# A change to a kernel

A Trainium2 kernel in Tile for eight cores. Each change is traced through the code before it is run; then its result is given, and at the end why.

## The inputs

From the reference program:

~~~python
kernel_name = 'mk_macaron_d1_jaxref_r8_2dfe1f'
_drawn_inputs = setup_float32
def setup_float32(seed: int=0):
    np.random.seed(seed)
    _w = jnp.asarray
    def _L0_attn_setup():
        import jax, jax.numpy as jnp
        import numpy as np
        HEADS = 16
        DIM_HEAD = 64
        SEG = 64
        THETA = 10000.0
        NEG_INF = -1e+30
        def _rotate_half(t):
            t2 = t.reshape(*t.shape[:-1], t.shape[-1] // 2, 2)
            return jnp.stack((-t2[..., 1], t2[..., 0]), axis=-1).reshape(t.shape)
        key = jax.random.key(0)
        ks = jax.random.split(key, 4)
        b, n, d = (2, 512, 128)
        dim_inner = HEADS * DIM_HEAD
        seq = jax.random.normal(ks[0], (b, n, d), dtype=jnp.float32)
        g_norm = jnp.ones((d,), dtype=jnp.float32)
        W_qkv = jax.random.normal(ks[1], (d, 3 * dim_inner), dtype=jnp.float32) * d ** (-0.5)
        W_out = jax.random.normal(ks[2], (dim_inner, d), dtype=jnp.float32) * dim_inner ** (-0.5)
        pm = jax.random.normal(ks[3], (2, HEADS, 16, DIM_HEAD), dtype=jnp.float32) * 0.02
        return {'seq': seq, 'g_norm': g_norm, 'W_qkv': W_qkv, 'W_out': W_out, 'pm': pm}
    _L0_attn_in = _L0_attn_setup()
    def _L0_ffn_setup():
        import jax, jax.numpy as jnp
        import numpy as np
        D_MODEL = 128
        N_EXPERTS = 8
        TOP_K = 2
        HIDDEN = 4 * D_MODEL
        key = jax.random.key(0)
        ks = jax.random.split(key, 6)
        B, S = (2, 256)
        x = jax.random.normal(ks[0], (B, S, D_MODEL), dtype=jnp.float32)
        shared_w1 = jax.random.normal(ks[1], (HIDDEN, D_MODEL), dtype=jnp.float32) * 0.02
        shared_w2 = jax.random.normal(ks[2], (D_MODEL, HIDDEN), dtype=jnp.float32) * 0.02
        experts_w1 = jax.random.normal(ks[3], (N_EXPERTS, HIDDEN, D_MODEL), dtype=jnp.float32) * 0.02
        experts_w2 = jax.random.normal(ks[4], (N_EXPERTS, D_MODEL, HIDDEN), dtype=jnp.float32) * 0.02
        gate_w = jax.random.normal(ks[5], (N_EXPERTS, D_MODEL), dtype=jnp.float32) * 0.02
        return {'x': x, 'shared_w1': shared_w1, 'shared_w2': shared_w2, 'experts_w1': experts_w1, 'experts_w2': experts_w2, 'gate_w': gate_w}
    _L0_ffn_in = _L0_ffn_setup()
    _d = {'L0_attn_seq': _L0_attn_in['seq'], 'L0_attn_g_norm': _L0_attn_in['g_norm'], 'L0_attn_W_qkv': _L0_attn_in['W_qkv'], 'L0_attn_W_out': _L0_attn_in['W_out'], 'L0_attn_pm': _L0_attn_in['pm'], 'L0_ffn_shared_w1': _L0_ffn_in['shared_w1'], 'L0_ffn_shared_w2': _L0_ffn_in['shared_w2'], 'L0_ffn_experts_w1': _L0_ffn_in['experts_w1'], 'L0_ffn_experts_w2': _L0_ffn_in['experts_w2'], 'L0_ffn_gate_w': _L0_ffn_in['gate_w']}
    _x0 = _d['L0_attn_seq']
    _d['L0_attn_seq'] = jax.random.normal(jax.random.fold_in(jax.random.key(0), 1), (8, 256, 128), dtype=_x0.dtype)
    del _x0
    return _d
def setup_float32(seed=0):
    import zlib
    import numpy as np
    out = dict(_drawn_inputs(seed))
    spreads = {'L0_attn_g_norm': (1.0, 0.2)}
    factors = {'L0_attn_pm': 31.897}
    for name, (base, spread) in spreads.items():
        noise = np.random.default_rng([zlib.crc32(name.encode()), seed]).standard_normal(out[name].shape)
        drawn = base * np.exp(spread * noise) if base else spread * noise
        out[name] = jnp.asarray(drawn.astype(out[name].dtype))
    for name, factor in factors.items():
        out[name] = (out[name] * factor).astype(out[name].dtype)
    return out
def setup_inputs():
    return {k: jnp.asarray(v).astype(jnp.bfloat16) for k, v in setup_float32(0).items()}
~~~

## The kernel

This version passes the check below.

~~~python
import numpy as np
import ml_dtypes
import concourse.bass as bass
import concourse.tile as tile
from concourse import mybir
BF = mybir.dt.bfloat16
F32 = mybir.dt.float32
AF = mybir.ActivationFunctionType
OP = mybir.AluOpType
AX = mybir.AxisListType
NEG = -1.0e30
BIG = 3.0e38
EPS_LN = 1e-5
EPS_RMS = float(np.finfo(np.float32).eps)
NWARM = 17
EPS_ATT = EPS_RMS * EPS_LN / (1.0 + EPS_RMS)
ALL = [list(range(8))]
def input_shard_spec():
    return {"L0_attn_seq": (("core_a", "core_b", "hbm"), None, None)}
def _consts():
    p = np.arange(128)
    c = p % 32
    t = np.arange(256)
    inv = 1.0 / (np.float32(10000.0) ** (np.arange(0, 64, 2, dtype=np.float32) / np.float32(64)))
    ang = t[None, :].astype(np.float32) * inv[c][:, None]
    cos, sin = np.cos(ang), np.sin(ang)
    i64 = np.arange(64)
    mask = np.where(i64[None, :] <= (p % 64)[:, None], 0.0, NEG)
    maskT = np.zeros((128, 64))
    maskT[64:] = np.where(i64[:, None] <= i64[None, :], 0.0, NEG)
    idd = np.concatenate([np.eye(64)] * 2)
    lsel = np.zeros((128, 4, 2, 64))
    psel = np.zeros((128, 2, 4, 16))
    dlt = np.zeros((128, 4))
    for seg in range(2):
        for h4 in range(4):
            for g in range(4):
                r = 16 * seg + h4 * 4 + g
                lsel[r, h4, seg] = -1.0
                psel[r, seg, h4] = -1.0
                dlt[r, g] = 1.0
    lsel[64:] = np.eye(64)[:, None, None, :]
    rt = np.zeros((128, 4, 64))
    rt[64:] = maskT[64:, None, :]
    hm = np.zeros((128, 8))
    sm = np.zeros((128, 2))
    for r in range(128):
        hm[r, r // 32] = 1.0
        hm[r, 4 + (r // 16) % 4] = 1.0
        sm[r, r // 64] = 1.0
    parts = [("ident", np.eye(128)), ("hm", hm), ("idd", idd), ("dlt", dlt), ("sm", sm), ("mask", mask), ("cos", cos), ("sin", sin),
             ("lsel", lsel.reshape(128, -1)), ("psel", psel.reshape(128, -1)), ("rt", rt.reshape(128, -1)), ("rt1", rt.reshape(128, -1))]
    off, o = {}, 0
    for n, a in parts:
        off[n] = (o, o + a.shape[1])
        o += a.shape[1]
    arr = np.concatenate([a for _, a in parts], axis=1).astype(ml_dtypes.bfloat16)
    return arr, off
def kernel(tc, ins, outs):
    nc = tc.nc
    with tc.tile_pool(name="w", bufs=1) as wp, tc.tile_pool(name="sb", bufs=1) as sb, \
            tc.tile_pool(name="wk", bufs=2) as wk:
        _body(nc, tc, ins, outs, wp, sb, wk)
def _body(nc, tc, ins, outs, wp, sb, wk):
    ps = {}
    def psum(h, y):
        if "cm" in ps:
            ps["cm"].__exit__(None, None, None)
            del ps["cm"]
        if h:
            ps["cm"] = tc.psum_pool(name=f"ps{h}", bufs=2, reuse_waits="tile")
            ps["p"], ps["h"], ps["y"] = ps["cm"].__enter__(), h, y
    def hps():
        return ps["p"].tile([128, 2, 512], F32, name="hps", tag="h", bufs=ps["h"])
    def yps(shape=(128, 512), dt=F32):
        return ps["p"].tile(list(shape), dt, name="yps", tag="y", bufs=ps["y"])
    arr, off = _consts()
    NA = off["hm"][1]
    cd = nc.inline_tensor(arr, name="kconst")
    xin = ins["L0_attn_seq"][0].rearrange("(c p) d -> p c d", p=128)
    xbf = sb.tile([128, 2, 128], BF, name="xbf")
    nc.sync.dma_start(out=xbf[:], in_=xin)
    warm = wp.tile([128, 256], BF, name="warm")
    nc.vector.memset(warm[:], 0.0)
    tiny = wp.tile([1, 8], F32, name="tiny")
    nc.scalar.activation(tiny[:, 0:1], warm[0:1, 0:1], AF.Silu)
    cst = wp.tile([128, arr.shape[1]], BF, name="cst")
    nc.scalar.dma_start(out=cst[:, 0:NA], in_=cd[:, 0:NA])
    def C(n, rows=slice(0, 128)):
        a, b = off[n]
        return cst[rows, a:b]
    ident = C("ident")
    gw = wp.tile([8, 128], BF, name="gw")
    nc.scalar.dma_start(out=gw[:], in_=ins["L0_ffn_gate_w"][:, :])
    pmk = wp.tile([16, 1024], BF, name="pmk")
    nc.scalar.dma_start(out=pmk[:].rearrange("p (h d) -> p h d", d=64), in_=ins["L0_attn_pm"][0].rearrange("h p d -> p h d"))
    s1n = wp.tile([128, 4, 128], BF, name="s1n")
    nc.scalar.dma_start(out=s1n[:], in_=ins["L0_ffn_shared_w1"].rearrange("(p c) d -> p c d", c=4))
    s2n = wp.tile([128, 512], BF, name="s2n")
    nc.scalar.dma_start(out=s2n[:], in_=ins["L0_ffn_shared_w2"][:, :])
    w1T, w2T = [], []
    w1d = ins["L0_ffn_experts_w1"].rearrange("e h d -> (e h) d")
    w2d = ins["L0_ffn_experts_w2"].rearrange("e d h -> (e d) h")
    gn = wp.tile([128, 1], BF, name="gn")
    pmv = wp.tile([128, 4, 64], BF, name="pmv")
    def pm_loads():
        for s in range(2):
            nc.gpsimd.dma_start(out=pmv[64 * s:64 * s + 64], in_=ins["L0_attn_pm"][1].rearrange("(g h) p d -> (h p) g d", h=4))
        nc.gpsimd.dma_start(out=gn[:], in_=ins["L0_attn_g_norm"].rearrange("(d o) -> d o", o=1))
    for lo, hi in ((0, 2), (2, 4), (4, 6), (6, 8)):
        n = hi - lo
        a = wp.tile([128, 1, 512 * n], BF, name=f"w1_{lo}")
        nc.sync.dma_start_transpose(out=a[:], in_=w1d[lo * 512:hi * 512, :])
        b = wp.tile([128, 4, 128 * n], BF, name=f"w2_{lo}")
        nc.sync.dma_start_transpose(out=b[:], in_=w2d[lo * 128:hi * 128, :])
        for r in range(n):
            w1T.append(lambda c, a=a, r=r: a[:, 0, r * 512 + c * 128: r * 512 + c * 128 + 128])
            w2T.append(lambda c, b=b, r=r: b[:, c, r * 128:(r + 1) * 128])
    sw1 = wp.tile([128, 4, 128], BF, name="sw1")
    sw2 = wp.tile([128, 4, 128], BF, name="sw2")
    w1T.append(lambda c: sw1[:, c, :])
    w2T.append(lambda c: sw2[:, c, :])
    wq = wp.tile([128, 3072], BF, name="wq")
    nc.sync.dma_start(out=wq[:, 0:2048], in_=ins["L0_attn_W_qkv"][:, 0:2048])
    nc.sync.dma_start(out=cst[:, NA:], in_=cd[:, NA:])
    nc.sync.dma_start(out=wq[:, 2048:3072], in_=ins["L0_attn_W_qkv"][:, 2048:3072])
    wo = wp.tile([128, 8, 128], BF, name="wo")
    nc.sync.dma_start(out=wo[:], in_=ins["L0_attn_W_out"].rearrange("(c p) d -> p c d", p=128))
    mhalf = wp.tile([128, 2], F32, name="mhalf")
    nc.gpsimd.memset(mhalf[:], -0.5)
    mv = wp.tile([128, 2, 8], F32, name="mv")
    nc.gpsimd.memset(mv[:], -BIG)
    lx = wp.tile([128, 2, 16], F32, name="lx")
    nc.gpsimd.memset(lx[:], -BIG)
    lsel, psel = C("lsel").rearrange("p (h j) -> p h j", j=128), C("psel")
    RT = [C(n).rearrange("p (g i) -> p g i", i=64) for n in ("rt", "rt1")]
    m2, vaug = [], []
    for T in range(2):
        c = wp.tile([128, 128], BF, name=f"m2_{T}")
        nc.gpsimd.memset(c[:], 0.0)
        m2.append(c)
        c = wp.tile([128, 16, 65], BF, name=f"vaug{T}")
        nc.gpsimd.memset(c[:, :, 64:65], 1.0)
        vaug.append(c)
    gwT = wp.tile([128, 8], BF, name="gwT")
    def ln_stats(xts, eps):
        n = len(xts)
        mvv = wk.tile([128, 2, 2], F32, name="bnag", tag="bnag")
        sts = []
        for xt in xts:
            st = wk.tile([128, 6], F32, name="bnst", tag="bnst")
            nc.vector.bn_stats(st[:], xt)
            sts.append(st)
        for i in range(n):
            nc.vector.bn_aggr(mvv[:, i], sts[i][:])
        rs = wk.tile([128, 2], F32, name="rs", tag="rs")
        nc.vector.tensor_scalar(mvv[:, 0:n, 1], mvv[:, 0:n, 1], scalar1=eps, scalar2=None, op0=OP.add)
        nc.gpsimd.tensor_tensor(rs[:, 0:n], mvv[:, 0:n, 1], mhalf[:, 0:n], OP.pow)
        return [(mvv[:, i], rs[:, i:i + 1]) for i in range(n)]
    def ln_xn(xt, mr):
        xn = wk.tile([128, 128], BF, name="xn", tag="xn")
        nc.vector.tensor_scalar(xn[:], xt, scalar1=mr[0][:, 0:1], scalar2=mr[1], op0=OP.subtract, op1=OP.mult)
        return xn
    def ln_tr(xn, big=False):
        if big:
            tp = hps()[:, 0, 0:64].bitcast(BF)
        else:
            tp = yps((128, 128), BF)[:]
        nc.tensor.transpose(tp, xn[:], ident)
        return tp
    def ln_evac(dst, tp, scale=None):
        if scale is None:
            nc.vector.tensor_copy(dst, tp)
        else:
            nc.vector.tensor_scalar(dst, tp, scalar1=scale, scalar2=None, op0=OP.mult)
    def gate_pe(xnTs):
        lp = yps()
        for i, x in enumerate(xnTs):
            nc.tensor.matmul(lp[:, i * 8:i * 8 + 8], x, gwT[:], start=True, stop=True, skip_group_check=True)
        return lp
    def gating(lp, Ts):
        n, t0 = len(Ts), Ts[0]
        L = lx[:, t0:t0 + n]
        nc.vector.tensor_copy(L[:, :, 0:8], lp[:, 0:8 * n].rearrange("p (n e) -> p n e", e=8))
        m8 = wk.tile([128, 2, 8], F32, name="m8", tag="m8")
        for i in range(n):
            nc.vector.max(m8[:, i], L[:, i, 0:8])
        nc.gpsimd.tensor_copy(mv[:, t0:t0 + n, 0:2], m8[:, 0:n, 0:2])
        d = wk.tile([128, 2], F32, name="gd", tag="gd")
        nc.gpsimd.tensor_tensor(d[:, 0:n], m8[:, 0:n, 0], m8[:, 0:n, 1], OP.subtract)
        w = wk.tile([128, 2, 8], F32, name="gw2", tag="gw2")
        for i in range(n):
            nc.gpsimd.tensor_scalar(w[:, i], L[:, i, 0:8], scalar1=m8[:, i, 0:1], scalar2=2.0, op0=OP.is_ge, op1=OP.mult)
        return L, m8, d, t0, n, w
    def gate_mid(a):
        L, m8, d, t0, n, w = a
        L2 = wk.tile([128, 2, 16], F32, name="L2", tag="L2")
        for i in range(n):
            nc.vector.match_replace(out=L2[:, i], in_to_replace=mv[:, t0 + i], in_values=L[:, i], imm_value=BIG)
        q = wk.tile([128, 2, 8], F32, name="gq", tag="gq")
        nc.gpsimd.tensor_scalar(q[:, 0:n], L2[:, 0:n, 0:8], scalar1=1.0e38, scalar2=0.25, op0=OP.is_ge, op1=OP.mult)
        return w, q, d, n
    def gate_th(a):
        w, q, d, n = a
        th = wk.tile([128, 2], F32, name="gp", tag="gp")
        nc.scalar.activation(th[:, 0:n], d[:, 0:n], AF.Tanh, scale=0.5)
        gt = wk.tile([128, 2, 8], F32, name="gt", tag="gt", bufs=3)
        for i in range(n):
            nc.gpsimd.tensor_scalar(gt[:, i], w[:, i], scalar1=-1.0, scalar2=th[:, i:i + 1], op0=OP.add, op1=OP.mult)
        nc.gpsimd.tensor_tensor(gt[:, 0:n], gt[:, 0:n], q[:, 0:n], OP.mult)
        nc.gpsimd.tensor_tensor(gt[:, 0:n], gt[:, 0:n], q[:, 0:n], OP.add)
        return gt
    GROUPS = [(0, 1), (2, 3), (8,), (4, 5), (6, 7)]
    def ffn_h(xnT, es):
        hp = hps()
        hv = hp[:].rearrange("p a (b t) -> p (a b) t", t=128)
        for k, e in enumerate(es):
            for c in range(4):
                nc.tensor.matmul(hv[:, k * 4 + c, :], w1T[e](c), xnT, start=True, stop=True)
        n = 4 * len(es)
        hs = wk.tile([128, 8, 128], BF, name="hs", tag="hs", bufs=4)
        nc.scalar.activation(hs[:, 0:n], hv[:, 0:n], AF.Silu)
        return hs
    def ffn_y(hs, es, gt, src, acc, last=None, defer=None):
        yp = yps()
        for k, e in enumerate(es):
            for c in range(4):
                nc.tensor.matmul(yp[:, k * 128:(k + 1) * 128], hs[:, k * 4 + c, :], w2T[e](c), start=(k == 0 and c == 0),
                                 stop=True, skip_group_check=True)
        def add():
            for k, e in enumerate(es):
                a = src if e == 0 else acc
                o = last if (last is not None and e == es[-1]) else acc
                nc.vector.scalar_tensor_tensor(o, yp[:, k * 128:(k + 1) * 128], 0.5 if e == 8 else gt[:, e:e + 1], a, op0=OP.mult, op1=OP.add)
        if defer is None:
            add()
        else:
            defer.append(add)
    hmf = wp.tile([128, 8], F32, name="hmf")
    gnf = wp.tile([128, 1], F32, name="gnf")
    pk = wp.tile([128, 4, 2, 16], BF, name="pk")
    pkb = wp.tile([128, 8, 4, 16], BF, name="pkb")
    pmvb = wp.tile([128, 4, 4, 65], BF, name="pmvb")
    QK = [wp.tile([128, 4, 4, 2, 80], BF, name=f"QK{T}") for T in range(2)]
    pkv = pk[:].rearrange("p g e k -> p (g e) k")
    def consts0():
        pps = yps()
        for g in range(4):
            for e in range(2):
                nc.tensor.matmul(pps[:, (g * 2 + e) * 16:(g * 2 + e) * 16 + 16], pmk[:, g * 256 + e: (g + 1) * 256: 2],
                                 C("ident", slice(0, 16))[:, 0:16], start=True, stop=True)
        nc.vector.tensor_copy(pk[:].rearrange("p a b c -> p (a b c)"), pps[:, 0:128])
        nc.vector.tensor_copy(hmf[:], C("hm"))
    def consts1():
        nc.vector.tensor_scalar(gnf[:], gn[:], scalar1=float((1.0 + EPS_RMS) ** -0.5), scalar2=None, op0=OP.mult)
        for T in range(2):
            for s in range(2):
                nc.gpsimd.tensor_copy(QK[T][:, :, 2:4, s, 64:80], pk[:])
        for k in range(4):
            nc.gpsimd.tensor_copy(pmvb[:, k, :, 64], hmf[:, 4:8])
    def consts2():
        for h in range(4):
            nc.vector.tensor_scalar(pkb[:, :, h, :], pkv, scalar1=hmf[:, h:h + 1], scalar2=None, op0=OP.mult)
    def consts3(x, eng):
        eng.tensor_scalar(pmvb[:, :, x, 0:64], pmv[:], scalar1=hmf[:, 4 + x:5 + x], scalar2=None, op0=OP.mult)
    every = [sb.tile([128, 8, 128], BF, name=f"every{T}") for T in range(2)]
    o = outs[0].rearrange("b (c p) d -> p c b d", p=128)
    x3 = [sb.tile([128, 128], F32, name=f"x3_{T}") for T in range(2)]
    xfT = [sb.tile([128, 128], BF, name=f"xfT_{T}") for T in range(2)]
    yo = [sb.tile([128, 128], BF, name=f"yo{T}") for T in range(2)]
    xaT = [sb.tile([128, 128], BF, name=f"xaT{T}") for T in range(2)]
    x2 = [sb.tile([128, 128], F32, name=f"x2_{T}") for T in range(2)]
    st8 = [dict() for _ in range(2)]
    def qk_pe(T, u, split=False):
        if split:
            hvs = [yps()[:].rearrange("p (b t) -> p b t", t=128) for _ in range(2)]
        else:
            hp = hps()
            hvs = [hp[:, k].rearrange("p (b t) -> p b t", t=128) for k in range(2)]
        qs = wk.tile([128, 8, 128], BF, name="qs", tag="qs", bufs=3)
        st8[T]["qs", u] = qs
        for w in range(2):
            ra = wk.tile([128, 8, 128], BF, name=f"r{w}", tag=f"r{w}")
            st8[T]["r", u, w] = ra
        for k in range(2):
            g = 2 * u + k
            for j, (base, e) in enumerate(((0, 0), (0, 1), (1024, 0), (1024, 1))):
                nc.tensor.matmul(hvs[k][:, j, :], wq[:, base + g * 256 + e: base + (g + 1) * 256: 2], xaT[T][:], start=True, stop=True)
            if split:
                nc.scalar.copy(qs[:, 4 * k:4 * k + 4], hvs[k])
        if not split:
            nc.scalar.copy(qs[:], hp[:].rearrange("p a (b t) -> p (a b) t", t=128))
    def rope_mul(T, u, w, eng=None, part=(0, 8)):
        a, b = part
        cs = C(("cos", "sin")[w])[:, T * 128:(T + 1) * 128].unsqueeze(1).to_broadcast([128, b - a, 128])
        (eng or nc.vector).tensor_tensor(st8[T]["r", u, w][:, a:b], st8[T]["qs", u][:, a:b], cs, OP.mult)
    def rope_add(T, u, w, eng):
        dst = QK[T][:, 2 * u:2 * u + 2].rearrange("p g j s k -> p (g j) s k")[:, :, :, 0:64]
        a, b = (st8[T]["r", u, i][:].rearrange("p j (s k) -> p j s k", k=64) for i in range(2))
        eng.tensor_tensor(dst[:, w::2], a[:, w::2], b[:, 1 - w::2], OP.add if w else OP.subtract)
    def v_pe(T):
        for n in range(2):
            yp = yps()
            nc.tensor.matmul(yp[:], xaT[T][:], wq[:, 2048 + n * 512: 2048 + (n + 1) * 512], start=True, stop=True)
            nc.scalar.copy(vaug[T][:, 8 * n:8 * n + 8, 0:64], yp[:].rearrange("p (b d) -> p b d", d=64))
    def hd(pair, h4):
        return pair[h4 // 2][:, h4 % 2]
    def s_mask(T):
        pr = [hps(), hps()]
        st8[T]["s"] = pr
        for h4 in range(4):
            Sv = hd(pr, h4)[:, 0:320].rearrange("p (g k) -> p g k", k=80)
            nc.tensor.matmul(Sv[:, :, 0:64], ident, C("mask").unsqueeze(1).to_broadcast([128, 4, 64]), start=True, stop=True, skip_group_check=True)
    def s_main(T, u):
        pr = st8[T]["s"]
        for g in (2 * u, 2 * u + 1):
            for e in range(2):
                for h4 in range(4):
                    r = slice(32 * h4, 32 * h4 + 32)
                    Sv = hd(pr, h4)[:, 0:320].rearrange("p (g k) -> p g k", k=80)
                    for s in range(2):
                        nc.tensor.matmul(Sv[s * 64:s * 64 + 64, g, :], QK[T][r, g, e, s, 0:64], QK[T][r, g, 2 + e, s, :],
                                         start=False, stop=True, skip_group_check=True, tile_position=(32 * h4, 64 * s))
    def s_max(T, i):
        if i == 0:
            st8[T]["m"] = wk.tile([128, 16], BF, name="m", tag="m")
        nc.vector.tensor_reduce(st8[T]["m"][:, 8 * i:8 * i + 8], st8[T]["s"][i][:, :, 0:320].rearrange("p a (g k) -> p a g k", k=80), AX.X, OP.max)
    def s_m2(T):
        nc.vector.tensor_tensor(m2[T][:, 0:32].rearrange("p (s k) -> p s k", k=16), st8[T]["m"][:].unsqueeze(1).to_broadcast([128, 2, 16]),
                                C("sm").unsqueeze(2).to_broadcast([128, 2, 16]), OP.mult)
    def m_t(T):
        mt = yps()
        nc.tensor.matmul(mt[:, 0:64], m2[T][:], C("idd"), start=True, stop=True)
        nc.vector.tensor_tensor(RT[T][0:32], mt[0:32, 0:64].unsqueeze(1).to_broadcast([32, 4, 64]),
                                C("dlt", slice(0, 32)).unsqueeze(2).to_broadcast([32, 4, 64]), OP.mult)
    def st_pk(T):
        avt = yps()
        st8[T]["ta"] = avt
        for g in range(4):
            for e in range(2):
                for s in range(2):
                    nc.tensor.matmul(avt[64 * s:64 * s + 64, g * 64:(g + 1) * 64], pkb[:, 2 * g + e].rearrange("p a b -> p (a b)"), QK[T][:, g, e, s, 0:64],
                                     start=(g == 0 and e == 0), stop=True, skip_group_check=True, tile_position=(0, 64 * s))
    def st_main(T, i):
        hp = hps()
        st8[T]["t", i] = hp
        for g in range(4):
            for e in range(2):
                for k in range(2):
                    r = slice(64 * i + 32 * k, 64 * i + 32 * k + 32)
                    for s in range(2):
                        nc.tensor.matmul(hp[s * 64:s * 64 + 64, k, g * 64:(g + 1) * 64], QK[T][r, g, 2 + e, s, 0:64], QK[T][r, g, e, s, 0:64],
                                         start=(g == 0 and e == 0), stop=True, skip_group_check=True, tile_position=(64 * i + 32 * k, 64 * s))
    def st_sub(T):
        nc.tensor.matmul(st8[T]["ta"][:, 0:256], psel, RT[T], start=False, stop=True, skip_group_check=True)
        for h4 in range(4):
            nc.tensor.matmul(st8[T]["t", h4 // 2][:, h4 % 2, 0:256], lsel[:, h4], RT[T], start=False, stop=True, skip_group_check=True)
    def exps(T):
        ex = wk.tile([128, 4, 256], BF, name="at", tag="at")
        apm = wk.tile([128, 256], BF, name="apm", tag="apm")
        nc.scalar.activation(apm[:], st8[T]["ta"][:, 0:256], AF.Exp, scale=0.125)
        for k in range(2):
            for i in range(2):
                nc.scalar.activation(ex[:, 2 * i:2 * i + 2, k * 128:k * 128 + 128], st8[T]["t", i][:, :, k * 128:k * 128 + 128], AF.Exp, scale=0.125)
        st8[T]["e"] = (ex, apm)
    def av_pe(T, i):
        ex, apm = st8[T]["e"]
        hp = hps()
        st8[T]["av", i] = hp
        for k in range(2):
            g = 2 * i + k
            for s in range(2):
                nc.tensor.matmul(hp[s * 64:s * 64 + 64, k, 0:260], apm[64 * s:64 * s + 64, g * 64:(g + 1) * 64],
                                 pmvb[64 * s:64 * s + 64, g].rearrange("p a b -> p (a b)"), start=True, stop=True,
                                 skip_group_check=True, tile_position=(64 * s, 64 * s))
        for k in range(2):
            g = 2 * i + k
            for h4 in range(4):
                for s in range(2):
                    nc.tensor.matmul(hp[s * 64:s * 64 + 64, k, h4 * 65:(h4 + 1) * 65], ex[s * 64:s * 64 + 64, h4, g * 64:(g + 1) * 64],
                                     vaug[T][s * 64:s * 64 + 64, 4 * g + h4, :], start=False, stop=True,
                                     skip_group_check=True, tile_position=(64 * s, 64 * s))
    def o_norm(T, gp):
        O = wk.tile([128, 8, 64], BF, name="O", tag="O", bufs=4)
        st8[T]["O", gp] = O
        v4 = st8[T]["av", gp][:, :, 0:260].rearrange("p a (h d) -> p a h d", d=65)
        rc = wk.tile([128, 2, 4], F32, name="rc", tag="rc")
        nc.vector.reciprocal(rc[:], v4[:, :, :, 64])
        nc.vector.tensor_tensor(O[:].rearrange("p (a h) d -> p a h d", h=4), v4[:, :, :, 0:64],
                                rc[:].unsqueeze(3).to_broadcast([128, 2, 4, 64]), OP.mult)
    def o_t(T, hf, eng=None):
        tp = yps((128, 4, 128), BF)
        ot = wk.tile([128, 4, 128], BF, name="ot", tag="ot", bufs=4)
        st8[T]["ot", hf] = ot
        Of = st8[T]["O", hf][:].rearrange("p g d -> p (g d)")
        for c in range(4):
            nc.tensor.transpose(tp[:, c, :], Of[:, c * 128:(c + 1) * 128], ident)
        if eng is None:
            nc.scalar.copy(ot[:], tp[:])
        else:
            eng.tensor_copy(ot[:], tp[:])
    def w_out(T):
        wps = yps()
        for c in range(8):
            nc.tensor.matmul(wps[:, 0:128], st8[T]["ot", c // 4][:, c % 4, :], wo[:, c, :], start=(c == 0), stop=(c == 7))
        st8[T]["wp"] = wps
    def fill(n, w=256, dst=None):
        st = dst is None
        if st:
            dst = yps()[:, 0:w]
        for _ in range(n):
            nc.tensor.matmul(dst, warm[:, 0:128], warm[:, 0:w], start=st, stop=True, skip_group_check=True)
    E = mybir.EngineType
    x1 = [sb.tile([128, 128], F32, name=f"x1_{T}") for T in range(2)]
    xnT = [sb.tile([128, 128], BF, name=f"xnT_{T}") for T in range(2)]
    with tc.manual_schedule(engines={E.PE, E.Activation, E.DVE, E.Pool}):
        psum(2, 4)
        fill(16)
        mr = [ln_stats([xbf[:, T, :]], EPS_LN)[0] for T in range(2)]
        pm_loads()
        hq = [[], []]
        dfr = []
        def y1(T, k, defer=False):
            ffn_y(*hq[T][k], gts[T], xbf[:, T, :], x1[T][:], defer=dfr if defer else None)
        def h1(T, k):
            hq[T].append((ffn_h(xnT[T][:], GROUPS[k]), GROUPS[k]))
        gps = yps()
        nc.tensor.matmul(gps[:, 0:8], gw[:, :], C("ident", slice(0, 8))[:, 0:8], start=True, stop=True)
        xn = ln_xn(xbf[:, 0, :], mr[0])
        tp = ln_tr(xn, True)
        nc.vector.tensor_copy(gwT[:], gps[:, 0:8])
        ln_evac(xnT[0][:], tp)
        fill(4, 128)
        xn = ln_xn(xbf[:, 1, :], mr[1])
        h1(0, 0)
        ln_evac(xnT[1][:], ln_tr(xn, True))
        consts0()
        lps = gate_pe([xnT[T][:] for T in range(2)])
        ga = gating(lps, [0, 1])
        h1(1, 0)
        swp = []
        for nat in (lambda c: s1n[:, c, :], lambda c: s2n[:, c::4]):
            tp = yps((128, 4, 128), BF)
            for c in range(4):
                nc.tensor.transpose(tp[:, c, :], nat(c), ident)
            swp.append(tp)
        nc.vector.tensor_copy(sw1[:], swp[0][:])
        ga = gate_mid(ga)
        gt = gate_th(ga)
        nc.vector.tensor_copy(sw2[:], swp[1][:])
        gts = [gt[:, T] for T in range(2)]
        h1(0, 1)
        h1(1, 1)
        y1(0, 0)
        y1(1, 0)
        h1(0, 2)
        y1(0, 1)
        h1(1, 2)
        y1(1, 1)
        consts1()
        consts3(0, nc.gpsimd)
        consts3(1, nc.gpsimd)
        h1(0, 3)
        y1(0, 2)
        h1(1, 3)
        y1(1, 2)
        consts2()
        y1(0, 3)
        h1(0, 4)
        y1(1, 3)
        consts3(3, nc.vector)
        h1(1, 4)
        y1(0, 4)
        mr0, = ln_stats([x1[0][:]], EPS_ATT)
        consts3(2, nc.gpsimd)
        nc.scalar.activation(tiny[:, 1:2], hq[1][4][0][0:1, 7, 0:1], AF.Exp)
        y1(1, 4)
        fill(4)
        xn0 = ln_xn(x1[0][:], mr0)
        tp0 = ln_tr(xn0)
        fill(3)
        ln_evac(xaT[0][:], tp0, gnf[:, 0:1])
        mr1, = ln_stats([x1[1][:]], EPS_ATT)
        psum(3, 2)
        qk_pe(0, 0, split=True)
        qk_pe(0, 1)
        s_mask(0)
        rope_mul(0, 0, 0, part=(0, 4))
        xn1 = ln_xn(x1[1][:], mr1)
        rope_mul(0, 0, 1, part=(0, 4))
        tp1 = ln_tr(xn1)
        rope_mul(0, 0, 0, part=(4, 8))
        rope_mul(0, 0, 1, part=(4, 8))
        rope_add(0, 0, 0, nc.gpsimd)
        ln_evac(xaT[1][:], tp1, gnf[:, 0:1])
        rope_add(0, 0, 1, nc.vector)
        fill(3, 192, dst=st8[0]["s"][0][:, 0, 320:512])
        qk_pe(1, 0)
        v_pe(0)
        rope_mul(0, 1, 0)
        rope_mul(0, 1, 1)
        rope_mul(1, 0, 1, eng=nc.gpsimd)
        rope_add(0, 1, 0, nc.vector)
        rope_add(0, 1, 1, nc.vector)
        s_main(0, 0)
        fill(3, 192, dst=st8[0]["s"][0][:, 0, 320:512])
        s_main(0, 1)
        st_pk(0)
        qk_pe(1, 1)
        rope_mul(1, 0, 0)
        rope_add(1, 0, 0, nc.gpsimd)
        rope_add(1, 0, 1, nc.gpsimd)
        s_max(0, 0)
        s_max(0, 1)
        s_m2(0)
        st_main(0, 0)
        m_t(0)
        st_main(0, 1)
        st_sub(0)
        exps(0)
        rope_mul(1, 1, 0)
        rope_mul(1, 1, 1)
        rope_add(1, 1, 1, nc.vector)
        rope_add(1, 1, 0, nc.vector)
        v_pe(1)
        av_pe(0, 0)
        o_norm(0, 0)
        av_pe(0, 1)
        o_norm(0, 1)
        s_mask(1)
        o_t(0, 0)
        s_main(1, 0)
        s_main(1, 1)
        o_t(0, 1)
        s_max(1, 0)
        s_max(1, 1)
        w_out(0)
        s_m2(1)
        nc.vector.tensor_tensor(x2[0][:], st8[0]["wp"][:, 0:128], x1[0][:], OP.add)
        st_main(1, 0)
        st_main(1, 1)
        fill(2, 256, dst=st8[1]["t", 1][:, 1, 256:512])
        m_t(1)
        st_pk(1)
        fill(3, 256, dst=st8[1]["t", 1][:, 1, 256:512])
        st_sub(1)
        fill(4)
        exps(1)
        nc.scalar.activation(tiny[:, 2:3], st8[1]["e"][0][0:1, 3, 255:256], AF.Silu)
        mr0, = ln_stats([x2[0][:]], EPS_LN)
        xn0 = ln_xn(x2[0][:], mr0)
        ccm = tc.collective(replica_groups=ALL, shared_outs=[every[0][:], every[1][:]], sems=2)
        cc = ccm.__enter__()
        hq = [[], []]
        def h2(T, k):
            hq[T].append((ffn_h(xfT[T][:], GROUPS[k]), GROUPS[k]))
        def y2(T, k):
            ffn_y(*hq[T][k], gts[T], x2[T][:], x3[T][:], last=yo[T][:] if k == 4 else None)
        tp0 = ln_tr(xn0)
        ln_evac(xfT[0][:], tp0)
        av_pe(1, 0)
        o_norm(1, 0)
        av_pe(1, 1)
        h2(0, 0)
        lp = gate_pe([xfT[0][:]])
        o_norm(1, 1)
        ga = gating(lp, [0])
        h2(0, 1)
        o_t(1, 0, nc.vector)
        h2(0, 2)
        o_t(1, 1, nc.vector)
        ga = gate_mid(ga)
        gts[0] = gate_th(ga)[:, 0]
        h2(0, 3)
        w_out(1)
        nc.vector.tensor_tensor(x2[1][:], st8[1]["wp"][:, 0:128], x1[1][:], OP.add)
        mr1, = ln_stats([x2[1][:]], EPS_LN)
        y2(0, 0)
        h2(0, 4)
        xn1 = ln_xn(x2[1][:], mr1)
        y2(0, 1)
        tp1 = ln_tr(xn1)
        ln_evac(xfT[1][:], tp1)
        y2(0, 2)
        h2(1, 0)
        lp = gate_pe([xfT[1][:]])
        ga = gating(lp, [1])
        h2(1, 1)
        y2(0, 3)
        ga = gate_mid(ga)
        gts[1] = gate_th(ga)[:, 0]
        y2(0, 4)
        inc0 = cc.remote_dma_broadcast_einops(every[0][:], yo[0][:], remote_sem=cc.sems[0], repeat="R p f -> S p R f")
        for k in range(2, 5):
            h2(1, k)
            y2(1, k - 2)
        y2(1, 3)
        y2(1, 4)
        inc1 = cc.remote_dma_broadcast_einops(every[1][:], yo[1][:], remote_sem=cc.sems[1], repeat="R p f -> S p R f")
        cc.wait_inc(cc.sems[0], inc0, acquire=[every[0][:]])
        nc.sync.dma_start(out=o[:, 0], in_=every[0][:])
        cc.wait_inc(cc.sems[1], inc1, acquire=[every[1][:]])
        nc.sync.dma_start(out=o[:, 1], in_=every[1][:])
        ccm.__exit__(None, None, None)
        psum(0, 0)
~~~

## The check

Each version is built for the chip and then run in the instruction-level simulator with its race detector on. The run must end, and the outputs must be finite and agree with the reference within bounds. A version can fail by a data race, a semaphore race, a deadlock, NaN or inf, wrong values, a read of memory that it has not written, or a refusal by the build. The simulator fills memory that was never written with NaN and refuses most reads of bytes that still belong to an earlier tile. Tile gives a tile its slot at its first write; tiles of one tag take their slots in the order in which the code first writes them, while other ready work may be reordered; a deadlock over slots is found when the kernel is built. The race detector takes semaphore waits and drains, with what follows from them, as order. Queue order serves between TensorE's matmuls and transposes, except in the row-tile case below; on another engine it does not order a compute instruction's write after an earlier compute instruction's read, whatever the distance. It also counts as data races, when nothing orders them, two engines on one PSUM bank and 32-partition quadrant, reads included; two matmuls from different row tiles of one tiling mode into one bank and quadrant; and two Pool instructions in which different Q7 cores both read or both write the same 16 partitions, the cores being counted from each operand's start partition. A wait on an engine's compute instruction covers its earlier compute instructions. Most reads of SBUF or PSUM bytes last written under another tensor's name are refused, padding included.

## Change 1, to the kernel above

~~~diff
--- before.py
+++ after.py
@@ -264,7 +264,7 @@
     def consts3(x, eng):
         eng.tensor_scalar(pmvb[:, :, x, 0:64], pmv[:], scalar1=hmf[:, 4 + x:5 + x], scalar2=None, op0=OP.mult)
     every = [sb.tile([128, 8, 128], BF, name=f"every{T}") for T in range(2)]
-    o = outs[0].rearrange("b (c p) d -> p c b d", p=128)
+    o = outs[0].rearrange("r (c a b) d -> c r a (b d)", c=2, a=16)
     x3 = [sb.tile([128, 128], F32, name=f"x3_{T}") for T in range(2)]
     xfT = [sb.tile([128, 128], BF, name=f"xfT_{T}") for T in range(2)]
     yo = [sb.tile([128, 128], BF, name=f"yo{T}") for T in range(2)]
@@ -590,16 +590,16 @@
         ga = gate_mid(ga)
         gts[1] = gate_th(ga)[:, 0]
         y2(0, 4)
-        inc0 = cc.remote_dma_broadcast_einops(every[0][:], yo[0][:], remote_sem=cc.sems[0], repeat="R p f -> S p R f")
+        inc0 = cc.remote_dma_broadcast_einops(every[0][:], yo[0][:], remote_sem=cc.sems[0], repeat="R (a b) f -> S (R a) b f", sizes=dict(a=16))
         for k in range(2, 5):
             h2(1, k)
             y2(1, k - 2)
         y2(1, 3)
         y2(1, 4)
-        inc1 = cc.remote_dma_broadcast_einops(every[1][:], yo[1][:], remote_sem=cc.sems[1], repeat="R p f -> S p R f")
+        inc1 = cc.remote_dma_broadcast_einops(every[1][:], yo[1][:], remote_sem=cc.sems[1], repeat="R (a b) f -> S (R a) b f", sizes=dict(a=16))
         cc.wait_inc(cc.sems[0], inc0, acquire=[every[0][:]])
-        nc.sync.dma_start(out=o[:, 0], in_=every[0][:])
+        nc.sync.dma_start(out=o[0], in_=every[0][:].rearrange("(r a) b f -> r a (b f)", a=16))
         cc.wait_inc(cc.sems[1], inc1, acquire=[every[1][:]])
-        nc.sync.dma_start(out=o[:, 1], in_=every[1][:])
+        nc.sync.dma_start(out=o[1], in_=every[1][:].rearrange("(r a) b f -> r a (b f)", a=16))
         ccm.__exit__(None, None, None)
         psum(0, 0)
~~~

### Trace

1. The diff, in order.
 - Hunk 1: `o` changes from `"b (c p) d -> p c b d"` (shape [128, 2, 8, 128]) to `"r (c a b) d -> c r a (b d)"` with c=2, a=16, so b=8 and the shape is [2, 8, 16, 1024].
 - Hunk 2: both broadcasts change `repeat` from `R p f -> S p R f` to `R (a b) f -> S (R a) b f`, a=16. They touch `every[T]`, `yo[T]`, `cc.sems[0]`, `cc.sems[1]`.
 - Hunk 2 also: the two output DMAs read `every[T][:].rearrange("(r a) b f -> r a (b f)", a=16)` and write `o[T]`.
 - No pool tag, PSUM bank, tile shape or semaphore count changes in the text.

2. Index map of the broadcast. `yo[T]` is [128, 128]: partition p = 8a + b, with a in 0..15 and b in 0..7. The destination in each receiving core is `every[T]`, [128, 8, 128], viewed as (R a) b f. Core R's token p goes to partition 16R + p//8, slot p%8.
 - R=0, p=0: partition 0, slot 0. R=0, p=9: partition 1, slot 1.
 - R=3, p=77: partition 48+9=57, slot 5.
 - R=7, p=127: partition 127, slot 7.
 Eight cores times 16 partitions fill 128 partitions, and 8 slots of 128 bf16 fill the 2048-byte row. Every byte is written exactly once, by disjoint senders.

3. Index map of the output. `o[T][r, a, b*128+d]` is outs row r, token T*128 + a*8 + b. The source view `(r a) b f -> r a (b f)` gives partition 16r + a, column b*128 + f. Core r's token 8a+b of half T therefore lands at token T*128+8a+b. For r=3, p=77, T=1: partition 57, slot 5 goes to row 3, token 128+72+5=205. The old form put p=77 of c=1 at 205 too. The values agree.

4. Does the store's source step partitions in a non-leading dim? The view is [8, 16, 1024] with r stepping 16 partitions, a stepping one partition and a contiguous run of 1024. The Trainium skill's DMA page warns that an SBUF-side access pattern whose non-leading dim steps whole partitions builds and runs, but takes the partition from dim 0 only and mis-addresses; its example is `(k p) f -> p k f`. Here r and a are nested in order: 16 rows times a equals r's step, so [16*row, 8], [row, 16] is one uniform walk of 128 partitions. By its strides it equals [row, 128]; on the DRAM side r steps 256*128 elements and a steps 1024, with 16*1024=16384, so r and a cannot merge there. The remaining question is whether the builder keeps the split on the SBUF side or normalises each side on its own. The passing code contains a related form: `pmk[:].rearrange("p (h d) -> p h d", d=64)` splits only the free dim, so it gives no answer. The printed lines do not show how the store is lowered.

5. The same question for the broadcast. The receiver writes partitions 16R..16R+15, a leading dim a of 16, then b and f within the row. The source `yo[T]` as (a b) f is partition step 8 for a, step 1 for b: 128 partitions in order, merging to [row, 128] on its own. The destination per sender is 16 partitions by 1024 elements; element order a, b, f agrees on both sides. The source's b stepping partitions carries the same exposure as step 4. The mapping reshapes [128 x 128] into [16 x 1024], a legal byte sequence if each side is addressed separately. `sizes=dict(a=16)` is a keyword whose acceptance the printed lines do not show.

6. Does the destination depend on R in the partition address? Before, R moved a free offset of 256 bytes; now it moves 16 partitions. Each sender's own offset has to be a runtime value either way, and R leads the group `(R a)`, so it is a single constant stride per R. Nothing printed refuses it.

7. Ordering. `inc0` is still the returned value and is passed to `wait_inc(cc.sems[0], inc0, acquire=[every[0][:]])`, so a changed count follows along. The store comes after its acquire, and its whole-tile read is covered. `every[T]` is under one name, written only by the broadcast. `yo[T]` is complete at `y2(T, 4)` before its send. The two halves use separate sems.

8. Transposes versus remote writes: the `dma_start_transpose` loads feed the weights that `h2` reads, long before the send. `acquire` is unaltered.

9. Weighing. Values, coverage and waits all agree. The riskiest access is the output store with r and a both on the partition axis; it closes if the uniform 16r + a walk is one partition walk, which the strides show. A build refusal of the split partition access, in the store or the send, is the main residual, followed by mis-addressed values. The forecast is a pass.

Verdict before the run: it passes the check (chance of passing: 69 in 100).

### Result

The version read memory that it had not written, or went out of bounds.

~~~text
concourse.bass_interp.WorkerFailure: Worker process crashed during simulation: 1 (exit code 1), 2 (exit code 1), 3 (exit code 1), 5 (exit code 1), 6 (exit code 1), 7 (exit code 1), 8 (exit code 1)
Worker 1 raised ValueError: every0_167: access pattern [[16384, 8], [1, 16384]] at element offset 0, with 2-byte elements, spans bytes [0, 32768) of each partition, counted from the tensor's first byte there, but the tensor's bytes there are [0, 2048). On trn2 a run past the end does not wrap into the next partition: it lands on whatever is allocated after the tensor in the same one. Keep the access inside the tensor, or allocate one tensor that covers the whole range
(The other workers' errors are in this exception's `raised`, and on stderr.)
~~~

## Trying a fix

Step 4 names the hazard but leaves it open, and step 9 wrongly closes it. The message's every0_167 pattern fits the store from `every[0]`: r steps 16 rows of 1024 elements, 16384, eight times. The a dim, 16 by 1024, has merged with the contiguous (b f) into [1, 16384]. That is 32768 bytes in one partition, whose tensor holds 2048. The changed `in_=` line sets this off, and the `every[1]` store repeats it. A repair must keep partitions in dim 0. One store per r gives [16, 1024] on both sides. The sends stay: that pattern's eight blocks match the store, while one sender fills only 16 partitions.

~~~diff
--- before.py
+++ after.py
@@ -599,7 +599,9 @@
         inc1 = cc.remote_dma_broadcast_einops(every[1][:], yo[1][:], remote_sem=cc.sems[1], repeat="R (a b) f -> S (R a) b f", sizes=dict(a=16))
         cc.wait_inc(cc.sems[0], inc0, acquire=[every[0][:]])
-        nc.sync.dma_start(out=o[0], in_=every[0][:].rearrange("(r a) b f -> r a (b f)", a=16))
+        for r in range(8):
+            nc.sync.dma_start(out=o[0, r], in_=every[0][16 * r:16 * r + 16].rearrange("a b f -> a (b f)"))
         cc.wait_inc(cc.sems[1], inc1, acquire=[every[1][:]])
-        nc.sync.dma_start(out=o[1], in_=every[1][:].rearrange("(r a) b f -> r a (b f)", a=16))
+        for r in range(8):
+            nc.sync.dma_start(out=o[1, r], in_=every[1][16 * r:16 * r + 16].rearrange("a b f -> a (b f)"))
         ccm.__exit__(None, None, None)
         psum(0, 0)
~~~

Each store now reads 16 partitions through dim 0 and 1024 elements inside the 2048-byte row, so the span closes. Both `acquire=` lists still cover every slice, and the sixteen stores write disjoint output rows. They add DMAs but no tiles. The main risk is the send: its source view splits the partitions of `yo[T]` into a and b, and could be refused or mis-addressed if the first run stopped before judging it. The likely outcome is a pass. Chance of passing: 77 in 100.

The patched version passed the check.

The run confirms that sixteen stores, each of 16 partitions by 1024 elements, cure the fault; the patched version was not run on a chip. Both sends stay as the change wrote them and pass with the stores. The patch gives up the single store per half. No printed run shows that one store per half, with r and a merged on the source alone, fails.

## Why change 1 failed

The rule that decides is in the Trainium skill's DMA page: an SBUF-side DMA takes its partition from dim 0 only, and later steps stay inside that partition's row. Before the change the store read `every[0][:]` unsplit, with p as dim 0. A chip would be harmed: such a DMA builds, runs and reads whatever is allocated after the tensor, so wrong bytes would go out (not run).

The trace in hindsight. Step 4 reached the right operand and cited the right rule, then step 9 closed it with "if the uniform 16r + a walk is one partition walk, which the strides show". It assumed without a check that r and a would merge. Step 9's "Values, coverage and waits all agree" is wrong about the values for the same reason: step 3's map holds for the indices of the view, not for the bytes that this DMA reads. A merge of a with the (b f) run was just as open, since a's step equals that run's length. The code hands over r as dim 0 and a as a later dim that steps whole partitions, the form the cited warning names; r and a being nested in order does not exempt it.

Step 5 said that the source's b "carries the same exposure as step 4". The patched version keeps that broadcast unchanged and passes, so no fault is shown there. Step 5's `sizes=dict(a=16)` doubt falls the same way. Step 9 ranked a build refusal first among the risks, yet the failing version stopped in simulation, at an access pattern's span.

To carry over. When a rearrange splits the partition axis of an SBUF tile used as a plain DMA operand, write out each dim as step and count, and treat any dim after the first that steps whole rows as a run inside one partition, even when the nested dims would walk the partitions in order.
